# A change to a kernel

A Trainium2 kernel in raw Bass. Each change is traced through the code before it is run; then its result is given, and at the end why.

## The inputs

From the reference program:

~~~python
kernel_name = 'mk_seq_postln_d1_jaxref_r4_fa05a4'
~~~

The reference program's inputs, by name, type and shape:

~~~text
L0_attn_x: float32 [8, 1024, 256]
L0_attn_Wq: float32 [256, 256]
L0_attn_bq: float32 [256]
L0_attn_Wk: float32 [256, 256]
L0_attn_bk: float32 [256]
L0_attn_Wv: float32 [256, 256]
L0_attn_bv: float32 [256]
L0_attn_Wo: float32 [256, 256]
L0_attn_bo: float32 [256]
L0_ffn_router_w0: float32 [256, 32]
L0_ffn_wg0: float32 [32, 256, 128]
L0_ffn_wu0: float32 [32, 256, 128]
L0_ffn_wd0: float32 [32, 128, 256]
L0_ffn_router_w1: float32 [256, 32]
L0_ffn_wg1: float32 [32, 256, 128]
L0_ffn_wu1: float32 [32, 256, 128]
L0_ffn_wd1: float32 [32, 128, 256]
~~~

## The kernel

This version passes the check below. Parts that the changes do not touch are left out, as marked.

~~~python
import numpy as np
import concourse.bass as bass
from concourse import mybir
from contextlib import ExitStack
F32, BF16, I32, U32 = mybir.dt.float32, mybir.dt.bfloat16, mybir.dt.int32, mybir.dt.uint32
F32R = mybir.dt.float32r
ALU, ACT, AX = mybir.AluOpType, mybir.ActivationFunctionType, mybir.AxisListType
P = 128
L, D, H, DH = 1024, 256, 16, 16
DC = D // P
G = 4
HALF = 512
# ... lines 13 to 30 left out
NE, HID, NG, TOPK = 32, 128, 2, 2
# ... lines 32 to 61 left out
ROW = D + 1
# ... lines 63 to 71 left out
def home(nb):
    return nb * L - 2 * P
def region(nb):
    return P + home(nb)
def list_rows(nb):
    return NE * region(nb) + 2 * SPILL
def scatter_rows(pool, source, g, kk, index, dram):
    return pool.indirect_dma_start(dram["rows"][g], bass.IndirectOffsetOnAxis(ap=index, axis=0), source, None)
def attention_phase(nc, nb, dram, keep, cols):
    b_jobs, a_jobs = schedule(nb)
    n_steps = SPB * nb
    first = min(b_jobs)
# ... lines 84 to 87 left out
    for t in range(first, steps_end):
# ... lines 89 to 101 left out
    with ExitStack() as ctx:
        sb = lambda name, shape, dt=F32: ctx.enter_context(nc.sbuf_tensor(name + "_sb", shape, dt))
# ... lines 104 to 106 left out
        w_q, w_k, w_v, w_o = (sb(n, [P, DC, D]) for n in ("w_q", "w_k", "w_v", "w_o"))
        bias = sb("bias", [P, 3, DC])
        bo_row = sb("bo_row", [P, D])
# ... lines 110 to 128 left out
        y = sb("y", [P, KC, D])
        stage = [sb(f"stage{i}", [P, TOPK, ROW]) for i in range(2)]
# ... lines 131 to 188 left out
        def rotate(eng, b, c, which):
# ... lines 190 to 194 left out
            eng.tensor_tensor(f[:, :], f[:, :], trig[:, 0, :], ALU.mult).then_inc(s_pool, 1)
            eng.tensor_tensor(swapped[:, :], swapped[:, :], trig[:, 1, :], ALU.mult).then_inc(s_pool, 1)
            eng.wait_ge(s_pool, at + 2)
            eng.tensor_tensor(f[:, :], f[:, :], swapped[:, :], ALU.add).then_inc(s_pool, 1)
# ... lines 199 to 205 left out
        def upper(vec, b, c, which):
# ... lines 207 to 212 left out
            vec.tensor_scalar(parts[which][:, 0, :].bitcast(I32), feat[which][:, :].bitcast(I32), TOP12, None,
                              ALU.bitwise_and).then_inc(s_mask, 1)
        def norm_o(eng, b):
# ... lines 216 to 218 left out
            for c in range(DC):
                o = o_feat[b % 2][:, c, :]
                eng.tensor_tensor(o, o, o_den[:, c, :], ALU.mult).then_inc(s_pool, 1)
                eng.wait_ge(s_pool, at + 2 * c + 1)
                eng.tensor_scalar(o, o, bias[:, 2, c:c + 1], None, ALU.add).then_inc(s_pool, 1)
        def choose(pool, b):
# ... lines 225 to 232 left out
            pool.tensor_scalar(keep["weight"][:, 0, :, tile], by(denom[:, :]), 0.5, None, ALU.mult).then_inc(s_route, 1)
# ... lines 234 to 236 left out
            pool.tensor_tensor(keep["weight"][:, 1, :, tile], by(exps[:, n * NE:]),
                               keep["weight"][:, 0, :, tile], ALU.mult).then_inc(s_route, 1)
        def rank_sums(pool, b):
# ... lines 240 to 246 left out
            pool.tensor_tensor(get(totals[:, :]), get(totals[:, :]),
                              keep["count"][:, :, :].unsqueeze(3).to_broadcast([P, NG, NE, KC]), ALU.add).then_inc(s_rank, 1)
            pool.wait_ge(s_rank, at + 4)
            pool.tensor_tensor(keep["count"][:, :, :], keep["count"][:, :, :],
                              get(incl[:, :])[:, :, :, KC - 1], ALU.add).then_inc(s_rank, 1)
            pool.wait_ge(s_rank, at + 5)
            pool.tensor_tensor(rr, rr, get(totals[:, :]).rearrange("p g e t -> p g t e"), ALU.add).then_inc(s_rank, 1)
            if b == nb - 1:
# ... lines 255 to 257 left out
                pool.tensor_scalar(far, rr, float(region(nb)), None, ALU.is_ge).then_inc(s_rank, 1)
                pool.wait_ge(s_rank, at + 7)
                pool.tensor_tensor(far, far, keep["spill"][:, :, :].unsqueeze(2).to_broadcast([P, NG, KC, NE]),
                                   ALU.mult).then_inc(s_rank, 1)
                pool.wait_ge(s_rank, at + 8)
                pool.tensor_tensor(rr, rr, far, ALU.add).then_inc(s_rank, 1)
                at += 3
            pool.wait_ge(s_rank, at + 6)
            pool.tensor_tensor(ii, rr, hot[0][:, :, :, :], ALU.mult).then_inc(s_rank, 1)
            pool.wait_ge(s_rank, at + 7)
            pool.tensor_tensor(rr, rr, hot[1][:, :, :, :], ALU.mult).then_inc(s_rank, 1)
        @block.sync
        def _(sp):
# ... lines 271 to 339 left out
            def blank(i):
                g, at = divmod(i * BLANK, NE)
                rows = dram["rows"][g][0:NE * region(nb), :].rearrange("(e r) w -> r e w", e=NE)
                if i == 0:
                    sp.wait_ge(s_ones, 2 * NSTK + 4)
                if at == 0:
                    spill = dram["rows"][g][NE * region(nb):, :].rearrange("(e r) w -> r e w", e=2)
                    sp.dma_start(spill[0:P], keep["blank"][:, :].unsqueeze(1).to_broadcast([P, 2, ROW])).then_inc(s_blank, 16)
                sp.dma_start(rows[0:P, at:at + BLANK, :], keep["blank"][:, :].unsqueeze(1).to_broadcast([P, BLANK, ROW])
# ... lines 349 to 361 left out
            def stage_in(b, t):
# ... lines 363 to 366 left out
                sp.dma_start(stage[t % 2][:, :, 0:D], dram["x1"][m * P:(m + 1) * P, :].unsqueeze(1).to_broadcast([P, TOPK, D])
# ... lines 368 to 398 left out
        def _(pool):
# ... lines 400 to 412 left out
            for _, name, args in pool_order:
# ... lines 414 to 420 left out
                elif name == "bias_y":
                    b, = args
                    pool.wait_ge(s_y, 16 * (b + 1))
                    pool.tensor_tensor(y[:, :, :], y[:, :, :], bo_row[:, :].unsqueeze(1).to_broadcast([P, KC, D]),
                                       ALU.add).then_inc(s_pool, 1)
# ... lines 426 to 431 left out
                elif name == "list":
# ... lines 433 to 439 left out
                    pool.tensor_copy(rows[:, :, D:ROW].bitcast(I32), keep["place"][:, :, m:m + 1]).then_inc(s_marked, 1)
# ... lines 441 to 445 left out
        def _(act):
# ... lines 447 to 459 left out
            def values(b, i):
# ... lines 461 to 463 left out
                act.activation(v_sb[b % 2][:, i * H * VW:(i + 1) * H * VW].rearrange("p (h d) -> p h d", d=VW)[:, :, 0:DH],
                               src[:, 0:D].rearrange("p (h d) -> p h d", d=DH), ACT.Copy).then_inc(s_bdrain, 1)
# ... lines 466 to 477 left out
            for t in range(first, steps_end):
                if 0 <= t < n_steps:
                    for j in HEADS:
# ... lines 481 to 483 left out
                        act.activation(probs[t % NPR][:, j, :], src[:, :], ACT.Exp,
                                       scale=float(DH) ** -0.5).then_inc(s_bdrain, 1)
# ... lines 486 to 512 left out
        def _(pe):
# ... lines 514 to 536 left out
            def values(b, i):
                out = b_tile()
                for dc in range(DC):
                    ins = pe.matmul(out[:, 0:D], x_t[:, dc, i * P:(i + 1) * P], w_v[:, dc, :],
# ... lines 541 to 555 left out
            def project_out(b, i):
                out = a_tile()
                pe.wait_ge(s_pool, norm_o_done(b))
                for c in range(DC):
                    ins = pe.matmul(out[:, 0, 0:D], o_feat[b % 2][:, c, i * P:(i + 1) * P], w_o[:, c, :],
# ... lines 561 to 616 left out
            for t in range(first, steps_end):
# ... lines 618 to 645 left out
        def _(vec):
# ... lines 647 to 651 left out
            def add_heads(b, i):
                src = arrived()
                vec.wait_ge(s_pool, pool_no[("bias_y", (b,))] + 1)
                vec.tensor_tensor(y[:, i, :], src[:, 0, 0:D], y[:, i, :], ALU.add).then_inc(s_adrain, 1)
# ... lines 656 to 665 left out
            def split_max(u):
# ... lines 667 to 669 left out
                vec.tensor_scalar(max_parts[:, :, 0, :].bitcast(I32), maxima[u % 2][:, :, :].bitcast(I32), TOP12, None,
# ... lines 671 to 682 left out
            def norm(b):
# ... lines 684 to 695 left out
                vec.scalar_tensor_tensor(shift[:, :], mean_var[:, :, 0], -1.0, rstd[:, :], ALU.mult, ALU.mult).then_inc(s_norm, 1)
# ... lines 697 to 713 left out
            def route(b):
# ... lines 715 to 717 left out
                vec.tensor_reduce(denom[:, :], exps[:, 0:n * NE].rearrange("p (a e) -> p a e", e=NE), AX.X, ALU.add).then_inc(s_route, 1)
# ... lines 719 to 731 left out
            def ranks(b):
# ... lines 733 to 735 left out
                vec.tensor_tensor_scan(incl[:, :], con("scan"), totals[:, :], 0.0, ALU.mult, ALU.add).then_inc(s_rank, 1)
                yield 6
            def spill():
# ... lines 739 to 741 left out
                vec.scalar_tensor_tensor(move[:, :, :], keep["count"][:, :, :], float(region(nb)), number, ALU.is_gt, ALU.mult).then_inc(s_spill, 1)
                yield 1
                vec.wait_ge(s_spill, 1)
                vec.tensor_reduce(spilling[:, :], move[:, :, :], AX.X, ALU.max).then_inc(s_spill, 1)
# ... lines 746 to 750 left out
                vec.tensor_scalar(move[:, :, :], move[:, :, :], float(SPILL), float((NE + 1) * region(nb) - home(nb)), ALU.mult, ALU.add).then_inc(s_spill, 1)
                yield 1
                vec.wait_ge(s_spill, 4)
                vec.scalar_tensor_tensor(move[:, :, :], number, float(-region(nb)), move[:, :, :], ALU.mult, ALU.add).then_inc(s_spill, 1)
                yield 1
            def ranks_of_choices(b):
# ... lines 757 to 761 left out
                vec.tensor_reduce(keep["rank"][:, 0, :, half], ii, AX.X, ALU.add).then_inc(s_rank, 1)
                yield 6
                vec.tensor_reduce(keep["rank"][:, 1, :, half], rr, AX.X, ALU.add).then_inc(s_rank, 1)
# ... lines 765 to 769 left out
                vec.scalar_tensor_tensor(listed[:, :, :, half], keep["expert"][:, :, :, half], float(region(nb)),
                                         keep["rank"][:, :, :, half], ALU.mult, ALU.add).then_inc(s_rank, 1)
# ... lines 772 to 794 left out
            vec.memset(keep["count"][:, :, :], float(P)).then_inc(s_set, 1)
            for kk in range(TOPK):
                vec.tensor_scalar(keep["place"][:, kk, :], con("iota")[:, 0:nb * KC], float(TOPK * P), con("spots")[:, kk:kk + 1],
                                  ALU.mult, ALU.add).then_inc(s_set, 1)
# ... lines 799 to 805 left out
            for t in range(first, steps_end):
# ... lines 807 to 810 left out
                if 0 <= ta < n_steps:
# ... lines 812 to 814 left out
                    for k in range(2):
                        src = arrived()
                        vec.tensor_reduce(maxima[u % 2][:, 1 - k, i:i + 1], src[:, :, :].rearrange("p a q -> p (a q)"), AX.X,
                                          ALU.max).then_inc(s_adrain, 1)
                between(t)
                for name, *args in a_jobs.get(t, []):
                    if name == "O":
                        add_heads(*args)
                    elif name == "L":
                        take_logits(*args)
                    else:
                        take_counts(*args)
            for _, _, chore in sorted(chores, key=lambda x: x[0]):
                for _ in chore:
                    pass
def inverse_root(vec, s_done, at, var, rstd, half_var, scratch):
    vec.tensor_scalar(half_var[:, :], var, EPS, None, ALU.add).then_inc(s_done, 1)
    yield 1
    vec.wait_ge(s_done, at + 1)
    vec.tensor_scalar(rstd[:, :].bitcast(I32), half_var[:, :].bitcast(I32), 1, None, ALU.arith_shift_right).then_inc(s_done, 1)
    yield 1
    vec.wait_ge(s_done, at + 2)
    vec.tensor_scalar(rstd[:, :].bitcast(I32), rstd[:, :].bitcast(I32), -1.0, float(RSQRT_SEED), ALU.mult, ALU.add).then_inc(s_done, 1)
    yield 1
    for i in range(3):
        vec.wait_ge(s_done, at + 3 + 3 * i)
        vec.tensor_tensor(scratch[:, :], rstd[:, :], rstd[:, :], ALU.mult).then_inc(s_done, 1)
        yield 1
        vec.wait_ge(s_done, at + 4 + 3 * i)
        vec.scalar_tensor_tensor(scratch[:, :], scratch[:, :], -0.5, half_var[:, :], ALU.mult, ALU.mult).then_inc(s_done, 1)
        yield 1
        vec.wait_ge(s_done, at + 5 + 3 * i)
        vec.scalar_tensor_tensor(rstd[:, :], scratch[:, :], 1.5, rstd[:, :], ALU.add, ALU.mult).then_inc(s_done, 1)
        yield 1
def tables(tiles):
    cols, width = const_layout(tiles)
    out = np.zeros((P, width), np.float32)
    trig = np.zeros((P, 2, L), np.float32)
    put = lambda name, v: out.__setitem__((slice(None), slice(cols[name][0], cols[name][0] + cols[name][1])), v)
    inv_freq = (np.float32(1.0) / np.float32(10000.0) ** (np.arange(0, DH, 2, dtype=np.float32) / np.float32(DH))).astype(np.float32)
    angle = (np.arange(L, dtype=np.float32)[:, None] * inv_freq[None, :]).astype(np.float32).T
    dim = np.arange(P) // (P // DH)
    trig[:, 0] = np.cos(angle)[dim % (DH // 2)]
    trig[:, 1] = (np.sin(angle)[dim % (DH // 2)] * np.where(dim < DH // 2, np.float32(-1), np.float32(1))[:, None])
    put("ident", np.eye(P, dtype=np.float32))
    put("tri", np.triu(np.ones((P, P), np.float32), 1))
    put("iota", np.arange(cols["iota"][1], dtype=np.float32)[None, :])
    put("scan", (np.arange(NG * NE * KC) % KC != 0).astype(np.float32)[None, :])
    put("pid", np.arange(P, dtype=np.float32)[:, None])
    put("spots", (np.arange(P)[:, None] * TOPK + np.arange(TOPK)[None, :]).astype(np.float32))
    return out, trig
def host_arrays(inp, nb):
    x = np.ascontiguousarray(inp["attn_x"][:nb])
    by_dim = np.arange(D).reshape(DC, P // DH, DH).transpose(0, 2, 1).reshape(D)
    chunks = lambda w: np.ascontiguousarray(w.reshape(DC, P, -1).transpose(1, 0, 2))
    out = {
        "x_t": np.ascontiguousarray(x.transpose(0, 2, 1).reshape(nb, DC, P, L).transpose(0, 2, 1, 3)),
        "x": np.ascontiguousarray(x.reshape(nb, KC, P, D).transpose(0, 2, 1, 3)),
        "w_q": chunks(inp["attn_Wq"].T[:, by_dim]),
        "w_k": chunks(inp["attn_Wk"].T[:, by_dim]),
        "w_v": chunks(inp["attn_Wv"].T),
        "w_o": chunks(inp["attn_Wo"].T),
        "bias": np.ascontiguousarray(np.stack([inp["attn_bq"][by_dim], inp["attn_bk"][by_dim], inp["attn_bv"]])
                                     .reshape(3, DC, P).transpose(2, 0, 1)),
        "bo_row": np.ascontiguousarray(np.broadcast_to(inp["attn_bo"][None, :], (P, D))),
        "router": chunks(np.concatenate([inp["ffn_router_w0"], inp["ffn_router_w1"]], axis=1)),
    }
    out["consts"], out["trig"] = tables(n_tiles(nb * L))
    by_chunk = lambda w: w.reshape(NE, DC, P, HID).transpose(2, 0, 1, 3)
    for g in range(NG):
        out[f"w_gu{g}"] = np.ascontiguousarray(np.stack([by_chunk(inp[f"ffn_wg{g}"]), by_chunk(inp[f"ffn_wu{g}"])], axis=3))
        out[f"w_d{g}"] = np.ascontiguousarray(inp[f"ffn_wd{g}"].transpose(1, 0, 2))
    return out
def expert_phase(nc, nb, dram, keep, cols):
    tokens = nb * L
    NT = n_tiles(tokens)
# ... lines 891 to 896 stand in the diff
    OWNER_STEPS = 27
    CUT_STEPS = OWNER_STEPS + 1 + 2 * (1 + NG)
    BACK_FROM, ADD_LAG = 6, 5
    def backs_at(n):
        span = NT - BACK_FROM - ADD_LAG - 3
        part = lambda i: min(TT, max(0, i) * TT // span)
        return range(part(n - NT - BACK_FROM), part(n - NT - BACK_FROM + 1))
    with ExitStack() as ctx:
        sb = lambda name, shape, dt=F32: ctx.enter_context(nc.sbuf_tensor(name + "_sb", shape, dt))
        ps = lambda name, shape: ctx.enter_context(nc.psum_tensor(name, shape, F32))
        sem = lambda name: ctx.enter_context(nc.semaphore(name))
        consts = keep["consts"]
        con = lambda name: consts[:, cols[name][0]:cols[name][0] + cols[name][1]]
        w_gu = [sb(f"w_gu{g}", [P, NE * DC * 2 * HID]) for g in range(NG)]
        w_d = sb("w_d", [P, SLOTS * D])
        down_at = lambda g: (WE if g == 0 else 0) * D
        acc = w_gu[0][:, 0:TT * D].rearrange("p (t d) -> p t d", d=D)
        x_rows = [sb(f"x_rows{i}", [P, ROW]) for i in range(NXG)]
        x_cols = [sb(f"x_cols{i}", [P, DC, P]) for i in range(NXT)]
        gate = [sb(f"gate{i}", [P, HID]) for i in range(2)]
        hidden = [sb(f"hidden{i}", [P, HID]) for i in range(2)]
        hidden_t = [sb(f"hidden_t{i}", [P, P]) for i in range(2)]
        y_rows = [sb(f"y_rows{i}", [P, D]) for i in range(NY)]
        back = [sb(f"back{i}", [P, TOPK, ROW]) for i in range(NBK)]
        pair = TOPK * D
        last = [w[:, i * pair:(i + 1) * pair].rearrange("p (k d) -> p k d", k=TOPK)
                for w, n in ((w_gu[1], NE * DC * 2 * HID // pair), (w_d, SLOTS * D // pair)) for i in range(n)][:TT]
        NB = len(last)
        cut = lambda y, at, n: y_rows[y][:, at:at + n]
        per_expert = lambda x: x.rearrange("p (g e) -> p g e", g=NG)
        n_int, n_fl, ends, ones_ne = (per_expert(cut(0, i * NG * NE, NG * NE)) for i in range(4))
        n_int = n_int.bitcast(I32)
        below = cut(1, 0, 2 * NG * NE).rearrange("p (h g e) -> p h g e", h=2, g=NG)
        first, held, moved = (cut(1, 2 * NG * NE + 2 * NG * i, 2 * NG).rearrange("p (h g) -> p h g", h=2) for i in range(3))
        again = cut(2, 4 * NG + 4, 2 * NG).rearrange("p (h g) -> p h g", h=2)
        spare_at = cut(2, 6 * NG + 4, 2)
        ones = cut(5, 0, P)
        owner = cut(2, 0, 4 * NG).rearrange("p (w h g) -> p w h g", w=2, h=2)
        tile_id = cut(2, 4 * NG, 2).unsqueeze(2)
# ... lines 936 to 942 stand in the diff
        rstd2, half_var2, newton2, shift2 = (flat[:, (16 + 2 * i) * KC:(18 + 2 * i) * KC].rearrange("p (b t) -> p b t", b=2)
                                             for i in range(4))
        ps_x = [ps(f"ps_x{i}", [P, 2 * DC, P]) for i in range(2)]
        ps_g = [ps(f"ps_g{i}", [P, 512]) for i in range(2)]
        ps_h = ps("ps_h", [P, 512])
        ps_y = [ps(f"ps_y{i}", [P, 512]) for i in range(2)]
        ps_id = ps("ps_id", [P, 512])
        s_wgu = [[sem(f"w_gu_in{g}_{c}") for c in range(WCHUNK)] for g in range(NG)]
        s_wd = [[sem(f"w_d_in{g}_{c}") for c in range(WCHUNK)] for g in range(NG)]
        s_route = sem("routing_step")
        s_tab, s_owner = sem("owners_transposed"), sem("owners_ready")
        s_cut, s_spare, s_spot = sem("cuts_ready"), sem("spare_places"), sem("spot_made")
        s_x = [sem(f"x_rows_in{i}") for i in range(NXG)]
        s_xt, s_xc = sem("x_transposed"), sem("x_cols_made")
        s_gu, s_silu, s_hid = sem("gate_up_done"), sem("gate_made"), sem("hidden_made")
        s_ht, s_htc, s_down, s_yr = sem("hidden_transposed"), sem("hidden_t_made"), sem("down_done"), sem("y_rows_made")
        s_placed = [sem(f"y_placed{i}") for i in range(NY)]
        s_back = [sem(f"back_in{i}") for i in range(NBK)]
        s_stage, s_marked = [sem(f"stage_in{i}") for i in range(NBK)], sem("stage_marked")
        s_listed = [sem(f"stage_listed{i}") for i in range(NBK)]
        s_add = sem("row_added")
        s_last = [sem(f"last_in{i}") for i in range(NB)]
        s_half, s_both = sem("second_choice_weighted"), sem("second_choice_added")
        s_norm, s_stat = sem("norm_step"), sem("row_statistics")
        s_scales, s_fin, s_out = sem("scales_ready"), sem("normalised"), keep["s_out"]
        block = ctx.enter_context(nc.Block())
        def load_weights(sp, g, c):
            w = DC * 2 * HID
            sp.dma_start(w_gu[g][:, c * WE * w:(c + 1) * WE * w],
                         dram[f"w_gu{g}"][:, c * WE:(c + 1) * WE].rearrange("p e c s h -> p (e c s h)")).then_inc(s_wgu[g][c], 16)
        def load_down(sp, g, c):
            at = down_at(g) + c * WE * D
            sp.dma_start(w_d[:, at:at + WE * D],
                         dram[f"w_d{g}"][:, c * WE:(c + 1) * WE].rearrange("p e d -> p (e d)")).then_inc(s_wd[g][c], 16)
        def weights_at(i):
            return [i // WE] if i % WE == 0 and i < NE else []
        W0_FIRST = 2
        W0_AT = [2 * c for c in range(WCHUNK - W0_FIRST)]
        W1_AT = [40 + 8 * c for c in range(WCHUNK)]
        def placed(eng, n):
            eng.wait_ge(s_placed[n % NY], 16 * (n // NY + 1))
        def list_used(eng, m):
            eng.wait_ge(s_listed[m % NBK], 16 * TOPK * (m // NBK + 1))
        def load_stage(sp, m):
            n = (nb - 1) * KC + m % KC
            if m >= NBK:
                list_used(sp, m - NBK)
            sp.dma_start(back[m % NBK][:, :, 0:D], dram["x1"][n * P:(n + 1) * P, :].unsqueeze(1).to_broadcast([P, TOPK, D])
                         ).then_inc(s_stage[m % NBK], 16)
        def load_rows(sp, n):
            g, i = divmod(n, NT)
            if n == 0:
                for i2 in range(2):
                    sp.wait_ge(keep["s_list"][i2], 16 * LISTS * (nb - 1) * KC // 2)
            if i == 0:
                for m in range(KC - NBK, KC):
                    list_used(sp, g * KC + m)
            if n >= NXG:
                sp.wait_ge(s_xt, n - NXG + 1)
                sp.wait_ge(s_spot, n - NXG + 1)
            row = 2 * NG + (i // P) * NG + g
            at = sp.value_load(owner_row[row:row + 1, i % P:i % P + 1], min_val=0, max_val=list_rows(nb) - P)
            sp.dma_start(x_rows[n % NXG][:, :], dram["rows"][g][bass.ds(at, P), :]).then_inc(s_x[n % NXG], 16)
        def stored(eng, g):
            for i in range(NY):
                placed(eng, NT * (g + 1) - 1 - i)
        def load_last(sp, t):
            if t >= NB:
                sp.wait_ge(s_add, TOPK * TT + t - NB + 1)
            sp.dma_start(last[t % NB],
                         dram["y"][1][t * P * TOPK:(t + 1) * P * TOPK, :].rearrange("(p k) d -> p k d", k=TOPK)
                         ).then_inc(s_last[t % NB], 16)
        @block.sync
        def _(sp):
            for m in range(NBK):
                load_stage(sp, m)
            for c in range(W0_FIRST):
                load_weights(sp, 0, c)
                load_down(sp, 0, c)
            for m in range(NBK, KC):
                load_stage(sp, m)
            sp.wait_ge(s_owner, 1)
            for n in range(NXG):
                load_rows(sp, n)
            for m in range(KC, KC + NBK):
                load_stage(sp, m)
            for n in range(N):
                if n < KC - NBK:
                    load_stage(sp, KC + NBK + n)
                if n + NXG < N:
                    load_rows(sp, n + NXG)
                if n in W0_AT:
                    load_weights(sp, 0, W0_FIRST + W0_AT.index(n))
                    load_down(sp, 0, W0_FIRST + W0_AT.index(n))
                if n in W1_AT:
                    load_weights(sp, 1, W1_AT.index(n))
                if n == W1_AT[-1] + 8:
                    load_down(sp, 1, 0)
                if n == NT - NXG + 2:
                    sp.wait_ge(s_down, NT)
                    for c in range(1, WCHUNK):
                        load_down(sp, 1, c)
            stored(sp, 1)
            for t in range(TT):
                load_last(sp, t)
        @block.gpsimd
        def _(pool):
# ... lines 1050 to 1056 stand in the diff
                n = (nb - 1) * KC + t
                at = (nb - 1) % 2 * KC + t
                rows = back[m % NBK]
                pool.wait_ge(s_stage[m % NBK], 16 * (m // NBK + 1))
                pool.tensor_copy(rows[:, :, D:ROW].bitcast(I32), keep["place"][:, :, n:n + 1]).then_inc(s_marked, 1)
                pool.wait_ge(s_marked, m + 1)
                for kk in range(TOPK):
                    scatter_rows(pool, rows[:, kk, :], g, kk, keep["listed"][:, kk, g, at:at + 1], dram).then_inc(s_listed[m % NBK], 16)
            for m in range(KC):
                list_stage(m)
            for n in range(N):
                place_y(n)
                if n < KC:
                    list_stage(KC + n)
            pool.wait_ge(s_add, TOPK * TT)
            for t in range(TT):
                pool.wait_ge(s_half, t + 1)
                pool.tensor_tensor(acc[:, t, :], acc[:, t, :], last[t % NB][:, 1, :], ALU.add).then_inc(s_both, 1)
        @block.scalar
        def _(act):
            def columns(n):
                act.wait_ge(s_xt, n + 1)
                if n - NXT + 1 > 0:
                    act.wait_ge(s_gu, n - NXT + 1)
                act.activation(x_cols[n % NXT][:, :, :], ps_x[n % 2][:, 0:DC, :], ACT.Copy).then_inc(s_xc, 1)
            def load_back(t):
                if t == 0:
                    act.wait_ge(s_gu, NT)
                    stored(act, 0)
                    for m in range(NG * KC - NBK, NG * KC):
                        list_used(act, m)
                if t >= NBK:
                    act.wait_ge(s_add, TOPK * (t - NBK + 1))
                act.dma_start(acc[:, t, :], dram["x1"][t * P:(t + 1) * P, :]).then_inc(s_back[t % NBK], 16)
                act.dma_start(back[t % NBK][:, :, 0:D],
                              dram["y"][0][t * P * TOPK:(t + 1) * P * TOPK, :].rearrange("(p k) d -> p k d", k=TOPK)
                              ).then_inc(s_back[t % NBK], 16)
            for n in range(-1, N):
                if n >= 0:
                    act.wait_ge(s_gu, n + 1)
                    if n - 1 > 0:
                        act.wait_ge(s_hid, n - 1)
                    act.activation(gate[n % 2][:, :], ps_g[n % 2][:, 0:HID], ACT.Silu).then_inc(s_silu, 1)
                for m in ((0, 1) if n == -1 else (n + 2,)):
                    if m < N:
                        columns(m)
                for t in backs_at(n):
                    load_back(t)
            def weigh(t):
                act.wait_ge(s_last[t % NB], 16 * (t // NB + 1))
                act.activation(last[t % NB][:, 1, :], last[t % NB][:, 1, :], ACT.Copy,
                               scale=keep["weight"][:, 1, 1, t:t + 1]).then_inc(s_half, 1)
            def finish(b):
                act.wait_ge(s_scales, b + 1)
                for i in range(KC):
                    t = b * KC + i
                    act.activation(acc[:, t, :], acc[:, t, :], ACT.Identity, bias=shift2[:, b % 2, i:i + 1],
                                   scale=rstd2[:, b % 2, i:i + 1]).then_inc(s_fin, 1)
                act.wait_ge(s_fin, KC * (b + 1))
                act.dma_start(dram["out"][b].rearrange("(t p) d -> p t d", p=P),
                              acc[:, b * KC:(b + 1) * KC, :]).then_inc(s_out, 16)
            for b in range(nb + 1):
                if b < nb:
                    for i in range(KC):
                        weigh(b * KC + i)
                if b > 0:
                    finish(b - 1)
            act.wait_ge(s_out, 16 * nb)
        @block.tensor
        def _(pe):
            def owners():
                pe.wait_ge(s_route, OWNER_STEPS)
                pe.transpose(ps_id[0:4 * NG, 0:P], cut(2, 0, 4 * NG), con("ident")).then_inc(s_tab, 1)
            def transpose_x(n):
                pe.wait_ge(s_x[n % NXG], 16 * (n // NXG + 1))
                if n - 1 > 0:
                    pe.wait_ge(s_xc, n - 1)
                for dc in range(DC):
                    ins = pe.transpose(ps_x[n % 2][:, dc, :], x_rows[n % NXG][:, dc * P:(dc + 1) * P], con("ident"))
                ins.then_inc(s_xt, 1)
            def gate_up(n, e):
                g, i = divmod(n, NT)
                for c in weights_at(i):
                    pe.wait_ge(s_wgu[g][c], 16)
                pe.wait_ge(s_xc, n + 1)
                if n - 1 > 0:
                    pe.wait_ge(s_hid, n - 1)
                for dc in range(DC):
                    ins = pe.matmul(ps_g[n % 2][:, 0:2 * HID], x_cols[n % NXT][:, dc, :],
                                    w_gu[g][:, bass.ds(e * (DC * 2 * HID) + dc * 2 * HID, 2 * HID)],
                                    start=dc == 0, stop=dc == DC - 1)
                ins.then_inc(s_gu, 1)
            def transpose_h(n):
                pe.wait_ge(s_hid, n + 1)
                if n > 0:
                    pe.wait_ge(s_htc, n)
                pe.transpose(ps_h[:, 0:P], hidden[n % 2][:, :], con("ident")).then_inc(s_ht, 1)
            def down(n, e):
                g, i = divmod(n, NT)
                for c in weights_at(i):
                    pe.wait_ge(s_wd[g][c], 16)
                pe.wait_ge(s_htc, n + 1)
                if n - 1 > 0:
                    pe.wait_ge(s_yr, n - 1)
                pe.matmul(ps_y[n % 2][:, 0:D], hidden_t[n % 2][:, :], w_d[:, bass.ds(e * D + down_at(g), D)],
                          start=True, stop=True).then_inc(s_down, 1)
            def cuts():
                pe.wait_ge(s_owner, 1)
                pe.wait_ge(s_route, CUT_STEPS)
                for h in range(2):
                    ins = pe.matmul(ps_id[:, h * 2 * P:(h + 1) * 2 * P], ones[:, :], cut(3 + h, 0, 2 * P), start=True, stop=True)
                ins.then_inc(s_cut, 1)
            owners()
            cuts()
            expert = {}
            for n in range(N + 2):
                if n == 0:
                    transpose_x(0)
                    transpose_x(1)
                if n < N:
                    g, i = divmod(n, NT)
                    row = (i // P) * NG + g
                    expert[n] = pe.value_load(owner_row[row:row + 1, i % P:i % P + 1], min_val=0, max_val=NE - 1)
                    gate_up(n, expert[n])
                if 1 <= n <= N:
                    transpose_h(n - 1)
                if 2 <= n:
                    down(n - 2, expert.pop(n - 2))
                if n + 2 < N:
                    transpose_x(n + 2)
        @block.vector
        def _(vec):
            done = [0]
            def step(ins, chained=True):
                ins.then_inc(s_route, 1)
                done[0] += 1
                if chained:
                    vec.wait_ge(s_route, done[0])
            def owners():
                held_by = keep["count"][:, :, :]
                each = lambda x: x.unsqueeze(1).to_broadcast([P, 2, NG, NE])
                of_tile = lambda x: x.unsqueeze(3).to_broadcast([P, 2, NG, NE])
                ids = tile_id[:, :, :].to_broadcast([P, 2, NG])
                step(vec.memset(ones_ne[:, :, :], 1.0), chained=False)
                step(vec.tensor_scalar(n_int[:, :, :], held_by, float(P + 1), -1.0, ALU.max, ALU.add))
                step(vec.tensor_scalar(n_int[:, :, :], n_int[:, :, :], 7, None, ALU.arith_shift_right))
                step(vec.tensor_copy(n_fl[:, :, :], n_int[:, :, :]))
                for g in range(NG):
                    ins = vec.tensor_tensor_scan(ends[:, g, :], ones_ne[:, g, :], n_fl[:, g, :], 0.0, ALU.mult, ALU.add)
                    step(ins, chained=g == NG - 1)
                for hi in range(2):
                    step(vec.tensor_scalar(tile_id[:, hi, :], con("pid"), float(hi * P), None, ALU.add), chained=hi == 1)
                step(vec.tensor_tensor(below[:, :, :, :], each(ends[:, :, :]), of_tile(ids), ALU.is_le))
                step(vec.tensor_reduce(owner[:, 0, :, :], below[:, :, :, :], AX.X, ALU.add))
                step(vec.tensor_scalar(owner[:, 0, :, :], owner[:, 0, :, :], float(NE - 1), None, ALU.min))
                step(vec.tensor_tensor(below[:, :, :, :], below[:, :, :, :], each(n_fl[:, :, :]), ALU.mult))
                step(vec.tensor_reduce(first[:, :, :], below[:, :, :, :], AX.X, ALU.add))
                step(vec.tensor_tensor(below[:, :, :, :],
                                       con("iota")[:, 0:NE].unsqueeze(1).unsqueeze(1).to_broadcast([P, 2, NG, NE]),
                                       of_tile(owner[:, 0, :, :]), ALU.is_equal))
                step(vec.tensor_tensor(below[:, :, :, :], below[:, :, :, :], each(held_by), ALU.mult))
                step(vec.tensor_reduce(held[:, :, :], below[:, :, :, :], AX.X, ALU.add))
                step(vec.tensor_tensor(below[:, :, :, :],
                                       con("iota")[:, 0:NE].unsqueeze(1).unsqueeze(1).to_broadcast([P, 2, NG, NE]),
                                       of_tile(owner[:, 0, :, :]), ALU.is_equal))
                step(vec.tensor_tensor(below[:, :, :, :], below[:, :, :, :], each(keep["spill"][:, :, :]), ALU.mult))
                step(vec.tensor_reduce(moved[:, :, :], below[:, :, :, :], AX.X, ALU.add))
                step(vec.tensor_tensor(first[:, :, :], ids, first[:, :, :], ALU.subtract))
                step(vec.scalar_tensor_tensor(moved[:, :, :], first[:, :, :], float(home(nb) // P), moved[:, :, :],
                                              ALU.is_ge, ALU.mult))
                step(vec.tensor_scalar(first[:, :, :], first[:, :, :], float(P), float(2 * P), ALU.mult, ALU.add))
                step(vec.tensor_tensor(held[:, :, :], first[:, :, :], held[:, :, :], ALU.min))
                step(vec.tensor_tensor(again[:, :, :], first[:, :, :], held[:, :, :], ALU.subtract))
                step(vec.tensor_tensor(first[:, :, :], held[:, :, :], moved[:, :, :], ALU.add))
                step(vec.scalar_tensor_tensor(owner[:, 1, :, :], owner[:, 0, :, :], float(region(nb)), first[:, :, :],
                                              ALU.mult, ALU.add))
                step(vec.tensor_scalar(owner[:, 1, :, :], owner[:, 1, :, :], float(-P), None, ALU.add))
            owners()
            assert done[0] == OWNER_STEPS, done[0]
            vec.wait_ge(s_tab, 1)
            vec.tensor_copy(owner_row[:, :], ps_id[0:4 * NG, 0:P]).then_inc(s_owner, 1)
            def spares():
                step(vec.memset(ones[:, :], 1.0), chained=False)
                for h in range(2):
                    step(vec.tensor_scalar(spare_at[:, h:h + 1], con("pid"), float(tokens * TOPK + h * P * P), None, ALU.add), chained=False)
                    for g in range(NG):
                        step(vec.tensor_scalar(tiles_cut[h][:, g, :], con("ident"), again[:, h, g:g + 1], None, ALU.mult),
                             chained=False)
                assert done[0] == CUT_STEPS, done[0]
                vec.wait_ge(s_route, CUT_STEPS)
                for h in range(2):
                    for g in range(NG):
                        step(vec.tensor_scalar(spare[:, h, g, :], con("iota")[:, 0:P], float(P), spare_at[:, h:h + 1], ALU.mult, ALU.add),
                             chained=(h, g) == (1, NG - 1))
                vec.wait_ge(s_cut, 1)
                flat = spare[:, :, :, :].rearrange("p h g n -> p (h g n)")
                vec.scalar_tensor_tensor(flat.bitcast(I32), ps_id[:, :], con("pid"), flat, ALU.is_gt, ALU.mult).then_inc(s_spare, 1)
            spares()
            vec.wait_ge(s_spare, 1)
            def tile_work(n):
                if n < N:
                    vec.wait_ge(s_silu, n + 1)
# ... lines 1259 to 1267 stand in the diff
                if 1 <= n <= N:
                    m = n - 1
                    vec.wait_ge(s_ht, m + 1)
                    if m - 1 > 0:
                        vec.wait_ge(s_down, m - 1)
                    vec.tensor_copy(hidden_t[m % 2][:, :], ps_h[:, 0:P]).then_inc(s_htc, 1)
# ... lines 1274 to 1279 stand in the diff
                for kk in range(TOPK):
                    if kk:
                        vec.wait_ge(s_add, TOPK * t + kk)
                    vec.scalar_tensor_tensor(acc[:, t, :], back[t % NBK][:, kk, 0:D], keep["weight"][:, kk, 0, t:t + 1], acc[:, t, :],
                                             ALU.mult, ALU.add).then_inc(s_add, 1)
            for n in range(N + 2):
                tile_work(n)
                for t in backs_at(n - ADD_LAG):
                    add_first(t)
            def scales(b):
                two = b % 2
                at = (KC + 12) * b
                stats, mean_var, rstd, shift = stats2[:, two], mean_var2[:, two], rstd2[:, two], shift2[:, two]
                if b > 1:
                    vec.wait_ge(s_fin, KC * (b - 1))
                vec.wait_ge(s_stat, KC * (b + 1))
                for i in range(KC):
                    vec.bn_aggr(mean_var[:, i, :], stats[:, i, :]).then_inc(s_norm, 1)
                    yield
                vec.wait_ge(s_norm, at + KC)
                yield from inverse_root(vec, s_norm, at + KC, mean_var[:, :, 1], rstd, half_var2[:, two], newton2[:, two])
                vec.wait_ge(s_norm, at + KC + 12)
                vec.scalar_tensor_tensor(shift[:, :], mean_var[:, :, 0], -1.0, rstd[:, :], ALU.mult, ALU.mult).then_inc(s_scales, 1)
                yield
            def statistics(t):
                b, i = divmod(t, KC)
                vec.wait_ge(s_add, TOPK * TT + t + 1)
                vec.bn_stats(stats2[:, b % 2, i, :], acc[:, t, :]).then_inc(s_stat, 1)
            making = iter(())
            for t in range(TT):
                vec.wait_ge(s_both, t + 1)
                vec.scalar_tensor_tensor(acc[:, t, :], last[t % NB][:, 0, :], keep["weight"][:, 0, 1, t:t + 1], acc[:, t, :],
                                         ALU.mult, ALU.add).then_inc(s_add, 1)
                for _ in range(3):
                    next(making, None)
                if t % KC:
                    statistics(t - 1)
                if t % KC == KC - 1:
                    statistics(t)
                    for _ in making:
                        pass
                    making = scales(t // KC)
            for _ in making:
                pass
def build(nc, nb, a):
    tokens = nb * L
    cols, width = const_layout(n_tiles(tokens))
    with ExitStack() as ctx:
        sb = lambda name, shape, dt=F32: ctx.enter_context(nc.sbuf_tensor(name + "_sb", shape, dt))
        keep = {
            "rank": sb("rank", [P, TOPK, NG, 2 * KC]),
            "expert": sb("expert", [P, TOPK, NG, 2 * KC]),
            "listed": sb("listed", [P, TOPK, NG, 2 * KC], I32),
            "weight": sb("weight", [P, TOPK, NG, nb * KC]),
            "spill": sb("spill", [P, NG, NE]),
            "count": sb("count", [P, NG, NE]),
            "consts": sb("consts", [P, width]),
            "blank": sb("blank", [P, ROW]),
            "place": sb("place", [P, TOPK, nb * KC], I32),
            "s_list": [ctx.enter_context(nc.semaphore(f"rows_listed{i}")) for i in range(2)],
            "s_out": ctx.enter_context(nc.semaphore("out_written")),
        }
        dram = dict(a)
        dram["parts"] = nc.dram_tensor("parts_dram", [nb * DC, 2, NPART, P, L], F32, kind="Internal").ap()
        dram["den"] = nc.dram_tensor("den_dram", [nb, H, L], F32, kind="Internal").ap()
        dram["inv"] = nc.dram_tensor("inv_dram", [nb, H, L], F32, kind="Internal").ap()
        dram["x1"] = nc.dram_tensor("x1_dram", [tokens, D], F32, kind="Internal").ap()
        dram["rows"] = [nc.dram_tensor(f"rows_dram{g}", [list_rows(nb), ROW], F32, kind="Internal").ap() for g in range(NG)]
        dram["y"] = [nc.dram_tensor(f"y_dram{g}", [tokens * TOPK + n_tiles(tokens) * P, D], F32, kind="Internal").ap() for g in range(NG)]
        attention_phase(nc, nb, dram, keep, cols)
        expert_phase(nc, nb, dram, keep, cols)
def kernel(**inputs):
    import concourse.bacc as bacc
    from concourse.bass_utils import run_bass_kernel_spmd
    arrays = host_arrays({name[3:]: np.asarray(v) for name, v in inputs.items()}, 8)
    nb = arrays["x"].shape[0]
# ... lines 1356 to 1358 left out
    args["out"] = nc.dram_tensor("out", (nb, L, D), F32, kind="ExternalOutput").ap()
    build(nc, nb, args)
    return run_bass_kernel_spmd(nc, [arrays], core_ids=[0]).results[0]["out"]
~~~

## The check

Each version is built for the chip and then run in the instruction-level simulator with its race detector on. The run must end, and the outputs must be finite and agree with the reference within bounds. A version can fail by a data race, a semaphore race, a deadlock, NaN or inf, wrong values, a read of memory that it has not written, or a refusal by the build. The simulator fills memory that was never written with NaN and refuses most reads of bytes that still belong to an earlier tile.

## Change 1, to the kernel above

~~~diff
--- before.py
+++ after.py
@@ -891,6 +891,7 @@
     TT = nb * KC
     N = NG * NT
     NXG, NXT, NY, NBK = 8, 3, 6, 4
+    NSP = 2 * NY
     WCHUNK = 4
     WE = NE // WCHUNK
     SLOTS = NE + WE
@@ -936,7 +937,7 @@
         tiles_cut = [cut(3 + h, 0, 2 * P).rearrange("p (g n) -> p g n", g=NG) for h in range(2)]
         owner_row = sb("owner_row", [4 * NG, P], I32)
         spare = sb("spare", [P, 2, NG, P])
-        spot = [sb(f"spot{i}", [P, 1], I32) for i in range(NY)]
+        spot = [sb(f"spot{i}", [P, 1], I32) for i in range(NSP)]
         flat = x_cols[0][:, :, :].rearrange("p c q -> p (c q)")
         stats2 = flat[:, 0:2 * KC * 6].rearrange("p (b t s) -> p b t s", b=2, s=6)
         mean_var2 = flat[:, 12 * KC:16 * KC].rearrange("p (b t s) -> p b t s", b=2, s=2)
@@ -1050,7 +1051,7 @@
             def place_y(n):
                 pool.wait_ge(s_yr, n + 1)
                 pool.indirect_dma_start(dram["y"][n // NT],
-                                        bass.IndirectOffsetOnAxis(ap=spot[n % NY][:, :], axis=0),
+                                        bass.IndirectOffsetOnAxis(ap=spot[n % NSP][:, :], axis=0),
                                         y_rows[n % NY][:, :], None).then_inc(s_placed[n % NY], 16)
             def list_stage(m):
                 g, t = divmod(m, KC)
@@ -1259,9 +1260,9 @@
                     if n - 1 > 0:
                         vec.wait_ge(s_ht, n - 1)
                     g, i = divmod(n, NT)
-                    if n >= NY:
-                        placed(vec, n - NY)
-                    vec.tensor_tensor(spot[n % NY][:, :], x_rows[n % NXG][:, D:ROW].bitcast(I32),
+                    if n >= NSP:
+                        placed(vec, n - NSP)
+                    vec.tensor_tensor(spot[n % NSP][:, :], x_rows[n % NXG][:, D:ROW].bitcast(I32),
                                       spare[:, i // P, g, i % P:i % P + 1].bitcast(I32), ALU.max).then_inc(s_spot, 1)
                     vec.tensor_tensor(hidden[n % 2][:, :], gate[n % 2][:, :], ps_g[n % 2][:, HID:2 * HID],
                                       ALU.mult).then_inc(s_hid, 1)
@@ -1274,6 +1275,8 @@
                 if 2 <= n:
                     m = n - 2
                     vec.wait_ge(s_down, m + 1)
+                    if m >= NY:
+                        placed(vec, m - NY)
                     vec.tensor_copy(y_rows[m % NY][:, :], ps_y[m % 2][:, 0:D]).then_inc(s_yr, 1)
             def add_first(t):
                 vec.wait_ge(s_back[t % NBK], 16 * 2 * (t // NBK + 1))
~~~

### Trace

1. The hunks, in order.
- Hunk 1 adds `NSP = 2 * NY` = 12.
- Hunk 2 allocates 12 `spot` buffers of `[P, 1]` I32 in place of 6.
- Hunk 3: the scatter in `place_y(n)` reads its index from `spot[n % NSP]`; source `y_rows[n % NY]` and semaphore `s_placed[n % NY]` are unchanged.
- Hunk 4: in `tile_work(n)` VectorE's wait `placed(vec, n - NY)` becomes `placed(vec, n - NSP)` under `n >= NSP`, and the `tensor_tensor` max writes `spot[n % NSP]`.
- Hunk 5 adds `placed(vec, m - NY)` for `m >= NY` before the copy into `y_rows[m % NY]`.
- Touched: `spot`, `y_rows`, `s_placed`, `s_spot`, `s_yr`, `dram["y"]`.

2. Space and legality. Six more buffers of 4 bytes per partition; the growth is small and the total cannot be formed, as lines are left out. Dtypes, shapes and engines of both operands are as before, SBUF on VectorE and as the offset of an indirect DMA on GpSimd. No semaphore is added: `s_placed` still has `NY` = 6 entries.

3. What `placed` means. `placed(eng, n)` is `wait_ge(s_placed[n % NY], 16 * (n // NY + 1))`. `place_y(n)` adds 16 to `s_placed[n % NY]`. So `placed(eng, k)` asks for every scatter k, k-6, k-12, ... on that semaphore, provided scatter k+6 is not in flight at the same time. That proviso is tested in step 6.

4. Is `spot[n % 12]` written before the scatter reads it? VectorE writes it in `tile_work(n)` with `.then_inc(s_spot, 1)`. The scatter waits `pool.wait_ge(s_yr, n + 1)`. `s_yr` reaches n+1 with the copy of m = n, in `tile_work(n + 2)`, which waits `s_down >= n + 1`. The chain: the `spot` write, then the `hidden` write on the same VectorE queue (`s_hid` = n+1), `transpose_h(n)`, the `hidden_t` copy, `down(n)`, the `y_rows` copy. The Trainium skill's page "PSUM — Partial Sum Buffer" gives the VectorE queue as strict FIFO, and the increments are attached to engine instructions. The `spot` write stands two tile steps and several waited instructions ahead. Both sides use `n % NSP`: n = 0 slot 0, n = 7 slot 7, n = 12 slot 0. Every slot read by `place_y(n)` was written in `tile_work(n)`, since both run for n in 0..N-1. Slots 6 to 11 are first written at n = 6..11, before their first read.

5. Is `spot[n % 12]` overwritten while an older scatter still reads it? The previous reader is scatter n-12.
- n = 0..11: first write of each slot, no wait needed.
- n = 12: `placed(vec, 0)` waits `s_placed[0] >= 16`, scatter 0, the reader of slot 0.
- n = 19: `placed(vec, 7)` waits `s_placed[1] >= 32`, scatters 1 and 7; slot 7 was read by scatter 7.
- n = 50: `placed(vec, 38)` waits `s_placed[2] >= 16 * 7` = 112; 38 % 6 = 2, 38 // 6 = 6, and 50 % 12 = 38 % 12 = 2.
The semaphore and count match the reader on every trip. The wait sits directly before the write.

6. Can a new wait be met by different increments? The Trainium skill's page "DMA: Bandwidth & Descriptors" warns that two DMAs in flight on one semaphore let a wait pass early. Scatter k+6 is issued only after `s_yr >= k + 7`, the copy of m = k+6, and that copy now follows `placed(vec, m - NY)` = `placed(vec, k)`. So scatter k has fully landed before k+6 starts; each `s_placed[i]` carries one DMA at a time.
The wait of hunk 4 in `tile_work(n)` asks for scatter n-12. The latest copy VectorE has issued by then is m = n-3, in `tile_work(n - 1)`, so scatter n-6, on the same semaphore, may be in flight or done. Does that matter? The copy m = n-6, in `tile_work(n - 4)`, already waited `placed(vec, n - 12)` on this same engine with the same value. Example n = 12: `tile_work(8)` has m = 6 and waits `s_placed[0] >= 16`; `tile_work(12)` repeats it. The value was seen by VectorE before scatter n-6 could begin, the semaphore only rises, and the repeat is met at once by the same increments. No ambiguity arises.

7. Removed wait: what else did `placed(vec, n - NY)` guard? It covered the copy into `y_rows[(n - 2) % 6]`, whose previous reader is scatter n-8; that had been waited two trips earlier. Hunk 5 now guards it directly.
- m = 0..5: no earlier scatter on the slot.
- m = 6: `s_placed[0] >= 16`, scatter 0 read `y_rows[0]`.
- m = 13: `s_placed[1] >= 32`, scatter 7 read `y_rows[1]`.
- m = N-1, in `tile_work(N + 1)`: waits scatter N-7, the same slot.
The write after read is closed by `placed(vec, m - NY)`.

8. The first writes of `y_rows[0..5]` overwrite the tables cut from them (`cut(0..5)`, `ones`, `tiles_cut`, `owner`). These are trips m = 0..5, in `tile_work(2..7)`. The old wait began at n = 6 and named scatters only. The table readers are closed earlier: `vec.wait_ge(s_tab, 1)`, `vec.wait_ge(s_cut, 1)` and `vec.wait_ge(s_spare, 1)` all precede the first `tile_work`.

9. Did other engines lean on the removed wait? `load_rows` waits `s_xt` and `s_spot` for `x_rows`, which the scatter does not read; `s_spot` still rises once per n. `dram["y"][0]` is read after `stored(act, 0)` and `dram["y"][1]` after `stored(sp, 1)`, each waiting the last six scatters of the group, one per semaphore. For `stored(act, 0)`: could scatter k+6 of group 1 fill the count? By step 6 it starts only after scatter k is complete, so reaching the value implies k landed. `stored` and `placed` keep their arithmetic. Two scatters into one `dram["y"][g]` were already up to several in flight; their rows come from `place` and `spare`, whose values the diff leaves alone, and `spare_at` gives each tile its own spare rows.

10. Deadlock? In `tile_work(n)` VectorE waits for scatter n-12 and scatter n-8. Scatter n-8 needs `s_yr >= n - 7`, issued in `tile_work(n - 6)`. On the GpSimd queue `list_stage(KC + j)` stands between scatters for j < KC and waits `s_stage`, loaded by SP behind `load_rows` waits on `s_xt` and `s_spot`. The old code needed scatter n-6 at the start of `tile_work(n)`; the new needs only n-12 there and n-8 later in the trip. GpSimd issues scatters in order, and each new wait names an earlier scatter at the same or a later point than an old wait that passed through it. The dependences are weaker, so no cycle is added.

11. Weighing. No fault was found. The values computed are unchanged; only the ring depth of `spot` and the place of the waits move. The riskiest access is the copy into `y_rows[m % NY]` while scatter m-6 may still read it, closed by the added `placed(vec, m - NY)`, which also keeps one DMA per `s_placed` semaphore. The repeated wait of hunk 4 is already met when reached. The version is expected to pass.

Verdict before the run: it passes the check (chance of passing: 90 in 100).

### Result

The version failed with a data race.

~~~text
RaceCondition: Single-core race (core 0)
WRITE(y_dram0) without proper synchronization with prior op WRITE(y_dram0) that updates y_placed2 to 384, but this WRITE only waited on y_placed2 >= 368. Both are SDMA packets (numbered per (queue, engine) ring, over the whole run, in the order their producers registered them): prior is packet #396 on SWDGE queue 0 (qPoolDynamic) engine 0; current is packet #400 on SWDGE queue 0 (qPoolDynamic) engine 0: same ring (engine 0), but no packet from #396 up to (not including) #400 carries DMB or WB, and a bit on the later packet itself orders nothing before it. Remedy: DMB or WB on the earlier packe [cut]
Prior Instruction I-30828 :  PL DMACopy out=[dt.float32@y_dram0_set:[[256, 36736], [1, 256]]] in=[dt.float32@y_rows2_sb_set:[[256, 128], [1, 256]], dt.int32@spot8_sb_set:[[1, 128], [1, 1]], R[Pool_last_index_30826]] queue=qPoolDynamic mode=Copy oob_is_err=True cce_op=AluOpType.bypass single_packet=False ant_dge_precooked=False  update:S[y_placed2]+=16
Current Instruction I-30844 :  PL DMACopy out=[dt.float32@y_dram0_set:[[256, 36736], [1, 256]]] in=[dt.float32@y_rows0_sb_set:[[256, 128], [1, 256]], dt.int32@spot0_sb_set:[[1, 128], [1, 1]], R[Pool_last_index_30842]] queue=qPoolDynamic mode=Copy oob_is_err=True cce_op=AluOpType.bypass single_packet=False ant_dge_precooked=False  update:S[y_placed0]+=16
~~~

## Trying a fix

The prior write raises `y_placed2` to 384 = 16 * 24, so it is scatter 140 (`y_rows2`, `spot8`). The current one, on `y_rows0` and `spot0`, is likely scatter 144, assured only of 368, scatter 134. The remedy text is cut. Step 9 wrongly took the rows as distinct: past the last used tile, `owner` is clamped to `NE - 1` and `first` restarts at 0, so spare tiles repeat expert 31's rows; four such tiles, likely, make 144 repeat 140. Formerly `tile_work(146)` waited for scatter 140 before copy 144. Hunk 4's `placed(vec, n - NSP)` removed that; hunk 5 supplies only scatter 138. Copy m needs scatter m-4 again. Waiting there keeps the deeper `spot` ring and the moved wait.

~~~diff
--- before.py
+++ after.py
@@ -1276,6 +1276,6 @@
                     m = n - 2
                     vec.wait_ge(s_down, m + 1)
-                    if m >= NY:
-                        placed(vec, m - NY)
+                    if m >= NY - 2:
+                        placed(vec, m - NY + 2)
                     vec.tensor_copy(y_rows[m % NY][:, :], ps_y[m % 2][:, 0:D]).then_inc(s_yr, 1)
             def add_first(t):
~~~

Copy 144 now waits for `y_placed2` at 384, and scatter 144 follows that copy through `s_yr`, so the order 140 before 144 returns for every pair at distance four or more. Buffer reuse stays covered: copy m-2 waited for scatter m-6. No space is added, and the wait names the same scatter as the kernel before the change, later in the same trip, so a deadlock is unlikely. A repeat at distance below four would have been unordered before too. Chance of passing: 94 in 100.

The patched version passed the check.

The patched version passed, which bears out that the lost order of scatter 144 behind scatter 140 was the fault; it was not run on a chip. The "four such tiles" above must be read as expert 31's own tiles: their number, not that of the surplus tiles, is the distance of a repeat. Its load is not printed, so four is inferred from the pair in the message. The patch cures the fault by ordering the two writes. It gives up part of the room in the `y_rows` ring: copy m waits two scatters beyond what slot reuse needs. By the `spot` write of trip n VectorE has waited for scatter n-7, so at most seven of the 12 `spot` slots can be in use. Repeats closer than four stay unordered; `owners` could instead send surplus tiles to `spare`. The 12-deep `spot` ring was not tested alone.

## Why change 1 failed

The Trainium skill's page "DMA: Bandwidth & Descriptors" decides it: sharing a ring does not order two DMAs' writes, so two that write the same bytes need a completion wait. Before the change `placed(vec, n - NY)`, two trips ahead of the copy's index, gave that order at distance four. By the code both scatters carry identical bytes and `stored(act, 0)` precedes the read, so likely only the checker objects.

The trace in hindsight. Step 9 went wrong: "their rows come from `place` and `spare`, whose values the diff leaves alone, and `spare_at` gives each tile its own spare rows." It assumed that different tiles scatter to disjoint rows; the spare rows of a surplus tile are its own, but its `place` rows are not. No step ran `owners` for a tile id past the last `ends`, where `again` can be 0 and the real `place` rows are kept.

Step 7 asked what else the removed wait guarded and stopped at `y_rows`. That wait also put scatter m behind scatter m-4. After the change scatter m stood behind m-6 only, which left distances 4 and 5 open. The average load, `nb * L * TOPK / NE` = 512 rows, about 4 tiles per expert, made that gap likely to be hit. The patched version closes both distances.

Step 11's "No fault was found" and its forecast of a pass rest on step 9 and are wrong. The copy into `y_rows[m % NY]`, which it names as the riskiest access, was in fact guarded; the race was between two scatters into `dram["y"][0]`. The semaphore counts in steps 5 to 7 hold.

To carry over. When a change loosens a wait on the completion semaphore of DMA writes, compute how far back each write is ordered before and after, then run the address arithmetic, for clamped or surplus tiles too, to see whether two writes inside the newly opened distance name the same bytes.
